# A change to a kernel

A Trainium2 kernel in raw Bass for eight cores. Each change is traced through the code before it is run; then its result is given, and at the end why.

## The inputs

From the reference program:

~~~python
kernel_name = 'mk_cond_seq_d2_seqx_r4_e12c2b'
~~~

The reference program's inputs, by name, type and shape, before any split over the cores:

~~~text
x: float32 [8, 512, 288]
cond_1152: float32 [8, 288]
L0_cond_W_qkv: float32 [288, 864]
L0_cond_b_qkv: float32 [864]
L0_cond_W_proj: float32 [288, 288]
L0_cond_b_proj: float32 [288]
L0_cond_W_fc1: float32 [288, 1152]
L0_cond_b_fc1: float32 [1152]
L0_cond_W_fc2: float32 [1152, 288]
L0_cond_b_fc2: float32 [288]
L0_cond_W_ada: float32 [288, 1728]
L0_cond_b_ada: float32 [1728]
L1_cond_ln1_w: float32 [288]
L1_cond_ln1_b: float32 [288]
L1_cond_wq: float32 [288, 288]
L1_cond_wk: float32 [288, 288]
L1_cond_wv: float32 [288, 288]
L1_cond_wo: float32 [288, 288]
L1_cond_wo_b: float32 [288]
L1_cond_ln2_w: float32 [288]
L1_cond_ln2_b: float32 [288]
L1_cond_fc1_w: float32 [288, 1152]
L1_cond_fc1_b: float32 [1152]
L1_cond_fc2_w: float32 [1152, 288]
L1_cond_fc2_b: float32 [288]
L1_cond_ada_w: float32 [288, 1728]
L1_cond_ada_b: float32 [1728]
~~~

## The kernel

This version passes the check below. Parts that the changes do not touch are left out, as marked.

~~~python
import numpy as np
import concourse.bass as bass
from concourse import mybir
from contextlib import ExitStack
F32 = mybir.dt.float32
F32R = mybir.dt.float32r
ALU = mybir.AluOpType
ACT = mybir.ActivationFunctionType
AX = mybir.AxisListType
CORES, LAYERS = 8, 2
TOK, C, HEADS = 512, 288, 16
HD = C // HEADS
FF = 4 * C
P = 128
TT = TOK // P
HALF = TOK // 2
HT = HALF // P
TAIL = C - 2 * P
CREP = 2 * P + 3 * TAIL
KT_TAIL = 3 * TAIL + 2
FT = FF // P
PAIRS = (FT + 1) // 2
HP = HEADS // 2
SIDE = 64
SLOTS = 3
Q_PARTS = (0, 0, 1)
K_PARTS = (0, 1, 0)
KS = SLOTS * HD
KM = KS + 2
QK_UNITS = (((0, 0, 6), (0, 6, 6)), ((0, 12, 4), (1, 12, 4)), ((1, 0, 6), (1, 6, 6)))
QK_RING = 2
STACKS = ((2, ((0, 0), (0, 1))), (2, ((0, 2), (1, 0))), (2, ((1, 1), (1, 2))), (1, ((0, 0), (0, 1))),
          (1, ((1, 0), (1, 1))), (0, ((0, 0), (0, 1))), (0, ((0, 2), (1, 0))), (0, ((1, 1), (1, 2))))
GROUP = 4
GROUPS = HEADS // GROUP
VW = HD + 1
VPAD = (HEADS - 1) * VW + 32
PER_PAIR = 4
PER_GROUP = 2 * GROUP
NS = 2 * GROUPS * PER_GROUP
AHEAD = 13
BLOCKS = NS // GROUP
MX_RING = 4
W_RING = 3
SCALE = float(HD) ** -0.5
EPS = (1e-6, 1e-5)
(W_QKV0, W_QKV1, W_QKV_TAIL, W_PROJ, W_PROJ_TAIL, W_FC1_0, W_FC1_1, W_FC1_TAIL,
 W_FC2_0, W_FC2_1, W_FC2_2) = range(11)
CHUNKS = 11
TAILS = (W_QKV_TAIL, W_PROJ_TAIL, W_FC1_TAIL)
GATED = {W_PROJ: 0, W_PROJ_TAIL: 0, W_FC2_0: 1, W_FC2_1: 1, W_FC2_2: 1}
FC2_TILES = {W_FC2_0: (0, 4), W_FC2_1: (4, 8), W_FC2_2: (8, 9)}
ADA_ROWS = ((0, 1), (3,), (4,))
ADA_GATE = (None, 2, 5)
def pair_heads(unit, tile, lp):
    which, first, _ = QK_UNITS[unit][tile]
    return which, first // 2 + lp
def stack_of(which, p):
    return next(e for e, (u, ab) in enumerate(STACKS) if any(pair_heads(u, *x) == (which, p) for x in ab))
def schedule():
    steps = [("ada_c",), ("ada_load", 0, 0), ("w_load", 0, 0), ("w_load", 0, 1), ("w_load", 0, 2), ("consts",),
             ("ada_load", 0, 1), ("ada_load", 0, 2), ("b2_load",),
             ("ln", 0, 0, 0), ("w_split", 0, 0), ("w_split", 0, 1), ("w_split", 0, 2),
             ("tr", 0, 0, 0), ("ada_row", 0, 0), ("ada_t", 0, 0), ("mod", 0, 0, 0), ("split", 0, 0, 0), ("ln", 0, 0, 1)]
    steps += qk_steps(0, 0) + v_steps(0, 0) + [("w_load", 0, c) for c in FIRST_LOADS]
    steps += pre_steps(0, 1)[1:] + qk_steps(0, 1)
    steps += [("ada_gate", 0, 2), ("ada_row", 0, 1), ("ada_t", 0, 1), ("ada_row", 0, 2), ("ada_t", 0, 2), ("ada_gate", 0, 5),
              ("b2_gate", 0), ("ada_load", 1, 0)]
    steps += [("w_split", 0, W_PROJ), ("w_split", 0, W_PROJ_TAIL)]
    for layer in range(LAYERS):
        at = attention_steps(layer)
        extra = {t: [] for t in range(-AHEAD, NS)}
        for off, step in first_half_rest(layer):
            extra[off].append(step)
        if layer == 0:
            for off, step in ADA_AT:
                extra[off].append(step)
            for c in range(W_PROJ):
                extra[36 + 4 * c].append(("w_load", 1, c))
                extra[42 + 4 * c].append(("w_split", 1, c))
            for c in FIRST_LOADS:
                extra[58].append(("w_load", 1, c))
        for c, at_load, at_split in LATER_WEIGHTS[layer]:
            if at_load is not None:
                extra[at_load].append(("w_load", layer, c))
            extra[at_split].append(("w_split", layer, c))
        for off, step in early_half(layer):
            extra[EARLY_AT + off].append(step)
        steps.append(("attention", layer))
        for t in range(-AHEAD, NS):
            steps += at[t] + extra[t]
        for t in range(NS, NS + 8):
            steps += at[t]
        steps.append(("attention_end", layer))
        steps += late_steps(layer)
    return steps
def layer_start(layer, chunk):
    return layer == 0 and chunk in (W_QKV0, W_QKV1)
def split_counts(layer, chunk):
    tails = sum(n in TAILS for n in range(chunk + 1))
    return (CHUNKS - len(TAILS)) * layer + chunk + 1 - tails, len(TAILS) * layer + tails
def pre_steps(layer, h):
    return [("ln", 0, layer, h), ("tr", 0, layer, h), ("mod", 0, layer, h), ("split", 0, layer, h)]
def sel_steps(layer, h, unit):
    return [("sel", layer, h, e) for e, (u, _) in enumerate(STACKS) if u == unit]
def qk_steps(layer, h):
    if h == 1:
        return [("qk", layer, h, 2), ("qk_out", layer, h, 2)] + sel_steps(layer, h, 2)
    return ([("qk", layer, h, 2), ("qk", layer, h, 1), ("qk_out", layer, h, 2)] + sel_steps(layer, h, 2)
            + [("qk_out", layer, h, 1), ("qk", layer, h, 0)] + sel_steps(layer, h, 1) + [("qk_out", layer, h, 0)]
            + sel_steps(layer, h, 0))
def first_half_rest(layer):
    at = [(-AHEAD, ("v", layer, HT)), (-AHEAD + 1, ("v_out", layer, HT)), (-AHEAD + 1, ("v", layer, HT + 1)),
          (-AHEAD + 2, ("v_out", layer, HT + 1))]
    t = -AHEAD + 3
    for u in (1, 0):
        at += [(t, ("qk", layer, 1, u)), (t + 1, ("qk_out", layer, 1, u))]
        t += 3
        for step in sel_steps(layer, 1, u):
            at.append((t, step))
            t += 2
    return at
def v_steps(layer, h):
    tiles = [HT * h + i for i in range(HT)]
    return [("v", layer, tt) for tt in tiles] + [("v_out", layer, tt) for tt in tiles]
def early_half(layer):
    at = [(0, ("tro", layer, 0)), (1, ("tro_hi", layer, 0)), (1, ("tro_lo", layer, 0)),
          (3, ("proj", layer, 0)), (4, ("proj", layer, 1)), (5, ("x1", layer, 0)), (6, ("x1", layer, 1)),
          (7, ("ln", 1, layer, 0)), (11, ("tr", 1, layer, 0)), (13, ("mod", 1, layer, 0)), (14, ("split", 1, layer, 0))]
    for u in range(PAIRS):
        at += [(16 + 2 * u, ("fc1", layer, 0, u)), (17 + 2 * u, ("fc1_out", layer, 0, u))]
    return at
def late_steps(layer):
    late = (HT, HT + 1)
    steps = [("gelu", layer, 0), ("tro", layer, 1), ("tro_hi", layer, 1), ("tro_lo", layer, 1)]
    steps += [("hsplit", layer, 0, c) for c in range(3)]
    steps += [("proj", layer, tt) for tt in late] + [("x1", layer, tt) for tt in late]
    steps += [("ln", 1, layer, 1), ("fc2", layer, 0), ("x2", layer, 0), ("tr", 1, layer, 1), ("mod", 1, layer, 1),
              ("split", 1, layer, 1), ("fc2", layer, 1), ("x2", layer, 1)]
    more = layer < LAYERS - 1
    if more:
        steps.append(("ln", 0, layer + 1, 0))
    for u in range(PAIRS + 1):
        if u < PAIRS:
            steps.append(("fc1", layer, 1, u))
        if u >= 1:
            steps.append(("fc1_out", layer, 1, u - 1))
    if more:
        steps += pre_steps(layer + 1, 0)[1:3]
    steps += [("hsplit", layer, 1, c) for c in range(3)]
    if more:
        steps += [pre_steps(layer + 1, 0)[3], ("w_split", layer + 1, W_PROJ), ("w_split", layer + 1, W_PROJ_TAIL),
                  ("w_load", layer + 1, W_FC1_1), ("w_load", layer + 1, W_FC1_TAIL)]
    if more:
        qk = qk_steps(layer + 1, 0)
        steps += [("fc2", layer, HT), ("x2", layer, HT), ("fc2", layer, HT + 1), ("x2", layer, HT + 1)]
        steps += qk[:6] + [("ln", 0, layer + 1, 1)] + qk[6:] + v_steps(layer + 1, 0)
        steps += pre_steps(layer + 1, 1)[1:] + qk_steps(layer + 1, 1)
        steps.append(("w_split", layer + 1, W_FC1_TAIL))
    else:
        steps += [("fc2", layer, tt) for tt in late] + [("x2", layer, tt) for tt in late]
    return steps
def attention_steps(layer):
    at = {t: [] for t in range(-AHEAD, NS + 8)}
    for t in range(-AHEAD, NS):
        if t >= 0:
            at[t].append(("s2", layer, t))
        s = t + AHEAD
        if s < NS:
            at[t].append(("s1", layer, s))
            if s % PER_PAIR == PER_PAIR - 1:
                m = s // PER_PAIR
                at[t + 1].append(("mx_hi", layer, m))
                at[t + 2].append(("mx_lo", layer, m))
                at[t + 3].append(("mx", layer, m))
                at[t + 4].append(("mx_out", layer, m))
    for n in range(BLOCKS):
        at[GROUP * n + 5 if n < BLOCKS - 1 else NS].append(("pv", layer, n))
        if n % 2:
            end = GROUP * n + 6 if n < BLOCKS - 1 else NS
            at[end].append(("o_out", layer, n // 2))
            at[end + 1].append(("ot", layer, n // 2))
            at[end + 2].append(("o_norm", layer, n // 2))
    return at
FIRST_LOADS = (W_PROJ, W_PROJ_TAIL, W_FC1_0)
LATER_WEIGHTS = (
    ((W_FC1_0, None, -10), (W_FC1_1, -11, -2), (W_FC1_TAIL, -11, 0), (W_FC2_0, -8, 8), (W_FC2_1, 2, 16), (W_FC2_2, 3, 24)),
    ((W_FC1_0, None, -12), (W_FC1_1, None, -8), (W_FC2_0, -10, 2), (W_FC2_1, -6, 10), (W_FC2_2, -6, 16)))
EARLY_AT = 38
ADA_AT = ((-8, ("ada_row", 1, 0)), (-7, ("ada_load", 1, 1)), (-6, ("ada_t", 1, 0)), (4, ("ada_gate", 1, 2)),
          (5, ("ada_row", 1, 1)), (6, ("ada_load", 1, 2)), (7, ("ada_t", 1, 1)), (16, ("ada_row", 1, 2)),
          (17, ("ada_gate", 1, 5)), (18, ("ada_t", 1, 2)), (19, ("b2_gate", 1)))
STEPS = schedule()
NBANK = 8
S1_BANKS, S2_BANKS, PV_BANK, LIN_BANKS = (0, 1, 2), (3, 4), 5, (6, 7)
WIDE_BANKS = (6, 7, 0, 1, 2, 3, 4)
BANK = {}
def bank_units():
    had = [0] * NBANK
    turn = {}
    def add(ring, *unit):
        n = turn.get(ring, 0)
        turn[ring] = n + 1
        b = ring[n % len(ring)]
        BANK[unit] = (b, had[b])
        had[b] += 1
    lin = WIDE_BANKS
    for s in STEPS:
        if s[0] == "attention":
            lin = LIN_BANKS
        elif s[0] == "attention_end":
            lin = WIDE_BANKS
        elif s[0] == "s1":
            add(S1_BANKS, *s)
        elif s[0] == "s2":
            add(S2_BANKS, *s)
        elif s[0] == "pv" and s[2] % 2 == 0:
            add((PV_BANK,), "pv", s[1], s[2] // 2)
        elif s[0] == "tr":
            add(lin, "tr_main", *s[1:])
            add(lin, "tr_tail", *s[1:])
        elif s[0] == "tro":
            add(lin, "tro_main", *s[1:])
            add(lin, "tro_tail", *s[1:])
        elif s[0] in ("qk", "sel", "v", "proj", "fc1", "fc2", "ot", "mx", "ada_row", "ada_t", "ada_gate"):
            add(lin, *s)
bank_units()
def two_layers(nc, x_in, cond, mask_in, ident_in, W, out):
    ctx = ExitStack()
    with ctx:
        def sb(name, shape, dt=F32):
            return ctx.enter_context(nc.sbuf_tensor(name, list(shape), dt))
        def sem(name):
            return ctx.enter_context(nc.semaphore(name))
        def sems(name, count):
            return [sem(f"{name}{n}") for n in range(count)]
        w_qkv = sb("w_qkv", (P, 5, 3 * C), F32R)
        w_proj = sb("w_proj", (P, 5, C), F32R)
        w_fc1 = sb("w_fc1", (P, 5, FF), F32R)
        w_fc2 = sb("w_fc2", (P, 2, FT, C), F32R)
        w_stage = sb("w_stage", (P, W_RING, FF))
        q_stack = sb("q_stack", (P, HP, TOK), F32R)
        k_stack = sb("k_stack", (P, HP, TOK), F32R)
        qk_hi = sb("qk_hi", (P, QK_RING, 2, HALF), F32R)
        qk_lo = sb("qk_lo", (P, QK_RING, 2, HALF), F32R)
        sel = sb("sel", (P, 2, 2, 3, P), F32R)
        v_sb = sb("v_sb", (P, TT, VPAD))
        probs = sb("probs", (P, 2, GROUP, TOK))
        o_sb = sb("o_sb", (P, HALF))
        on = sb("on", (P, HT, CREP))
# ... lines 251 to 257 left out
        stats = sb("stats", (P, 2, HT, 6))
        mv = sb("mv", (P, 2, HT, 2))
        veps = sb("veps", (P, 2, HT))
        rstd = sb("rstd", (P, 2, HT))
        neghalf = sb("neghalf", (P, HT))
        mx = sb("mx", (P, MX_RING, 2, 2))
        mx_part = sb("mx_part", (P, MX_RING, 2, 2, 2), F32R)
        mx_rows = hid[0:4, 0, 0:MX_RING, :]
        ident = sb("ident", (P, P))
        lomask = sb("lomask", (P, 1))
        probs_flat = probs[:, :, :, :].rearrange("p a h n -> p (a h n)")
        ada_bufs = [a.rearrange("p (k n) -> p k n", k=3)
                    for a in (probs_flat[:, 0:6 * C], probs_flat[:, 6 * C:12 * C], uf[:, 0:6 * C])]
        def ada_buf(layer, pair):
            return ada_bufs[2 if layer else pair]
        csil = sb("csil", (P, 4, 3))
        csil_bc = sb("csil_bc", (P, 3, P))
        ada_rows = hf[0:2 * 32, :, :].rearrange("p k n -> p (k n)")[:, 0:CREP]
        mod_a = sb("mod_a", (P, LAYERS, 2, 3))
        mod_b = sb("mod_b", (P, LAYERS, 2, 3))
        mod_t = sb("mod_t", (P, 3))
        ln_wb = sb("ln_wb", (P, 4, 3))
        gate = sb("gate", (P, LAYERS, 2, C))
        gate_b2 = sb("gate_b2", (P, LAYERS, C))
        ps_bank = [ctx.enter_context(nc.psum_tensor(f"ps{n}", [P, TOK], F32)) for n in range(NBANK)]
        bank_done, bank_free = sems("bank_done", NBANK), sems("bank_free", NBANK)
        const_in, lomask_in, cond_in, x_in_sem, ln_in = sem("const_in"), sem("lomask_in"), sem("cond_in"), sems("x_in", 2), sem("ln_in")
        zeroed, v_ones, sel_step, sel_set, qk_ones = sem("zeroed"), sem("v_ones"), sem("sel_step"), sem("sel_set"), sem("qk_ones")
        cond_exp, cond_step, ada_in, b2_in = sem("cond_exp"), sem("cond_step"), sems("ada_in", 3), sem("b2_in")
        ada_step, gate_ready = sem("ada_step"), sem("gate_ready")
        w_in, w_gated, w_high, w_low = sems("w_in", W_RING), sem("w_gated"), sem("w_high"), sem("w_low")
        w_tail_step, w_tail = sem("w_tail_step"), sem("w_tail")
        ln_step, rstd_done, xn_ready = sems("ln_step", 2), sems("rstd_done", 2), sems("xn_ready", 2)
        mod_done, hi_done, lo_done = sems("mod_done", 2), sems("hi_done", 2), sems("lo_done", 2)
        qkh_done = sem("qkh_done")
        mx_hi, mx_lo, mx_in = sem("mx_hi"), sem("mx_lo"), sems("mx_in", MX_RING)
        pv_half = sem("pv_half")
        osum_done, on_ready, tro_hi = sem("osum_done"), sem("on_ready"), sem("tro_hi")
        gb_done, gelu_done = sem("gb_done"), sem("gelu_done")
        hid_hi, hid_lo_dve, hid_lo_pool = sem("hid_hi"), sem("hid_lo_dve"), sem("hid_lo_pool")
        stored = sem("stored")
        def wait(eng, s, value):
            if value > 0:
                eng.wait_ge(s, value)
        def bank_to_fill(eng, *unit):
            b, n = BANK[unit]
            wait(eng, bank_free[b], n)
            return ps_bank[b], bank_done[b]
        def bank_filled(eng, *unit):
            b, n = BANK[unit]
            eng.wait_ge(bank_done[b], n + 1)
            return ps_bank[b], bank_free[b]
        def taken_out(eng, *unit):
            b, n = BANK[unit]
            eng.wait_ge(bank_free[b], n + 1)
        def qk_use(layer, h, u):
            units = [s for s in STEPS if s[0] == "qk"]
            return units.index(("qk", layer, h, u))
        def qk_unit_before(n):
            return [s for s in STEPS if s[0] == "qk"][n][1:]
        def last_stack(layer, h, u):
            return ("sel", layer, h, max(e for e, (v, _) in enumerate(STACKS) if v == u))
        def ln_before(n, layer, h):
            norms = [s[1:] for s in STEPS if s[0] == "ln"]
            at = norms.index((n, layer, h))
            return norms[at - 1] if at else None
        def pair_no(layer, m):
            return NS // PER_PAIR * layer + m
        def pv_read(eng, layer, n):
            if n % 2 == 0:
                eng.wait_ge(pv_half, BLOCKS // 2 * layer + n // 2 + 1)
            else:
                bank_filled(eng, "pv", layer, n // 2)
        def weights_ready(eng, layer, chunk):
            main, tail = split_counts(layer, chunk)
            eng.wait_ge(w_low, main)
            eng.wait_ge(w_tail, tail)
# ... lines 335 to 360 left out
        def chunk_in(layer, chunk):
            n = CHUNKS * layer + chunk
            loads = sum(len(chunk_dmas(*divmod(m, CHUNKS))) for m in range(n + 1) if m % W_RING == n % W_RING)
            return w_in[n % W_RING], 16 * loads
        def stage(layer, chunk):
            return w_stage[:, (CHUNKS * layer + chunk) % W_RING, :]
        def qkv_over(eng):
            for tt in range(TT):
                taken_out(eng, "v", 0, tt)
            for h in range(2):
                for u in range(len(QK_UNITS)):
                    taken_out(eng, "qk", 0, h, u)
        block = ctx.enter_context(nc.Block())
        @block.sync
        def _(sp):
# ... lines 376 to 378 left out
            def load_ada(layer, pair):
                cols = slice(2 * C * pair, 2 * C * (pair + 1))
                w, b, buf, landed = W[layer]["ada"], W[layer]["b_ada"], ada_buf(layer, pair), ada_in[2 if layer else pair]
                if layer == 1:
                    before = (0, 2) if pair == 0 else (1, pair - 1)
                    taken_out(sp, "ada_row", *before)
                    if ADA_GATE[before[1]] is not None:
                        taken_out(sp, "ada_gate", before[0], ADA_GATE[before[1]])
                sp.dma_start(buf[:, 0:2, :], w[0:2 * P, cols].rearrange("(k p) n -> p k n", p=P)).then_inc(landed, 16)
                sp.dma_start(buf[0:TAIL, 2, :], w[2 * P:C, cols]).then_inc(landed, 16)
                sp.dma_start(buf[TAIL:TAIL + 1, 2, :], b[cols].rearrange("(o n) -> o n", o=1)).then_inc(landed, 16)
            def load_b2(layer):
                sp.dma_start(gate_b2[:, layer, :], W[layer]["b_fc2"].rearrange("(o n) -> o n", o=1).to_broadcast([P, C])).then_inc(b2_in, 16)
            def load_chunk(layer, chunk):
                n = CHUNKS * layer + chunk
                if n >= W_RING:
                    main, tail = split_counts(*divmod(n - W_RING, CHUNKS))
                    wait(sp, w_low, main)
                    wait(sp, w_tail, tail)
                for cols, rows, src in chunk_dmas(layer, chunk):
                    dst = w_stage[rows, n % W_RING, cols]
                    if src.shape[0] > P:
                        dst, src = dst.rearrange("p (k n) -> p k n", n=C), src.rearrange("(k p) n -> p k n", p=P)
                    sp.dma_start(dst, src).then_inc(w_in[n % W_RING], 16)
            def load_x(h):
                sp.dma_start(x[:, HT * h:HT * (h + 1), :],
                             x_in[0, HALF * h:HALF * (h + 1), :].rearrange("(t p) n -> p t n", p=P)).then_inc(x_in_sem[h], 16)
# ... lines 406 to 438 left out
        def _(pe):
            mm, tr = nc.tensor.matmul, nc.tensor.transpose
            pairs = [(0, 0), (1, 1), (2, 0), (3, 1), (0, 2), (1, 3)]
            def split_products(ps, left, right):
                for i, (a, w) in enumerate(pairs):
                    mm(ps, left(a if left.acts else w), right(w if left.acts else a), start=(i == 0), stop=False)
                return mm(ps, left(4), right(4), start=False, stop=True)
            class Acts:
                def __init__(self, kind, tok):
                    self.tile, self.tok, self.acts = hact[kind], tok, True
                def __call__(self, k):
                    return self.tile[0:P if k < 4 else KT_TAIL, k, self.tok]
            class Weights:
                def __init__(self, tile, cols):
                    self.tile, self.cols, self.acts = tile, cols, False
                def __call__(self, k):
                    return self.tile[0:P if k < 4 else KT_TAIL, k, self.cols]
            def transposes(src, main, tail):
                ps, done = bank_to_fill(pe, *main)
                for f in range(2):
                    for i in range(HT):
                        last = tr(ps[:, HALF * f + P * i:HALF * f + P * (i + 1)], src[:, i, P * f:P * (f + 1)], ident[:, :])
                last.then_inc(done, 1)
                ps, done = bank_to_fill(pe, *tail)
                for i in range(HT):
                    last = tr(ps[0:3 * TAIL, P * i:P * (i + 1)], src[:, i, 2 * P:CREP], ident[:, :])
                last.then_inc(done, 1)
            pe.wait_ge(const_in, 16)
            for step in STEPS:
# ... lines 468 to 492 left out
                elif kind == "ada_t":
# ... lines 494 to 497 left out
                    for f in range(2):
                        tr(ps[:, 64 * f:64 * f + n], ada_rows[0:n, P * f:P * (f + 1)], ident[0:n, 0:n])
                    tr(ps[0:3 * TAIL, 128:128 + n], ada_rows[0:n, 2 * P:CREP], ident[0:n, 0:n]).then_inc(done, 1)
                elif kind == "tr":
                    n, layer, h = args
# ... lines 503 to 566 left out
                elif kind == "pv":
# ... lines 568 to 578 left out
                    for a in range(2):
                        for j in range(GROUP):
                            c0 = VW * (GROUP * (g % GROUPS) + j)
                            last = mm(ps[32 * j:32 * (j + 1), 0:HALF], v_sb[:, 2 * kk + a, c0:c0 + 32],
                                      probs[:, n % 2, j, HALF * a:HALF * (a + 1)],
                                      start=(kk == 0 and a == 0), stop=(kk == 1 and a == 1))
                    last.then_inc(bank_done[PV_BANK] if kk else pv_half, 1)
                elif kind == "ot":
                    layer, g = args
# ... lines 588 to 629 left out
        def _(act):
            fn = nc.scalar.activation
            gelu = (ACT.Gelu_apprx_tanh, ACT.Gelu)
            for step in STEPS:
# ... lines 634 to 705 left out
                elif kind == "mx_hi":
                    layer, m = args
                    no = pair_no(layer, m)
                    taken_out(act, "s1", layer, PER_PAIR * m + PER_PAIR - 1)
                    fn(mx_part[:, no % MX_RING, :, :, 0], mx[:, no % MX_RING, :, :], ACT.Copy).then_inc(mx_hi, 1)
                elif kind == "mx_out":
                    layer, m = args
# ... lines 713 to 732 left out
                elif kind == "o_out":
                    layer, g = args
                    G = 2 * GROUPS * layer + g
                    ps, free = bank_filled(act, "pv", layer, g)
                    if G:
                        bank_filled(act, "ot", *divmod(G - 1, 2 * GROUPS))
                    fn(o_sb[:, :], ps[:, 0:HALF], ACT.Copy).then_inc(free, 1)
                elif kind == "tro_hi":
                    layer, h = args
                    ps, _ = bank_filled(act, "tro_main", layer, h)
                    fn(hact[1][:, 0:2, :].rearrange("p f n -> p (f n)"), ps[:, :], ACT.Copy).then_inc(tro_hi, 1)
                    ps, _ = bank_filled(act, "tro_tail", layer, h)
                    fn(hact[1][0:3 * TAIL, 4, :], ps[0:3 * TAIL, 0:HALF], ACT.Copy).then_inc(tro_hi, 1)
                elif kind == "fc1_out":
                    layer, h, u = args
                    H = 2 * layer + h
                    if u == 0:
# ... lines 750 to 752 left out
                        else:
                            taken_out(act, "ada_row", 1, 2)
                            taken_out(act, "ada_gate", 1, 5)
                    ps, free = bank_filled(act, "fc1", layer, h, u)
                    size = HALF * (min(2 * u + 2, FT) - 2 * u)
                    fn(uf[:, TOK * u:TOK * u + size], ps[:, 0:size], gelu[layer] if h else ACT.Copy).then_inc(free, 1)
                elif kind == "gelu" and args[1] == 0:
                    layer, h = args
                    for u in range(PAIRS):
                        taken_out(act, "fc1", layer, h, u)
                    for c in range(3):
                        part = uf[:, 3 * HALF * c:3 * HALF * (c + 1)]
                        fn(part, part, gelu[layer]).then_inc(gelu_done, 1)
        @block.vector
        def _(dve):
            v = nc.vector
            v.memset(csil[:, :, :], 0.0).then_inc(zeroed, 1)
            v.memset(ln_wb[:, :, :], 0.0).then_inc(zeroed, 1)
            v.memset(neghalf[:, :], -0.5)
            v.memset(mod_a[:, :, :, :], 0.0)
            v.memset(mod_b[:, :, :, :], 0.0)
            v.memset(hact[0][96:P, 4, :].bitcast(F32), 1.0)
            v.memset(hact[1][96:P, 4, :].bitcast(F32), 1.0)
            v.memset(v_sb[:, :, :], 0.0).then_inc(v_ones, 1)
            dve.wait_ge(v_ones, 1)
            def norm(n, layer, h):
                H = 2 * layer + h
                st, avg, src = stats[:, n, :, :], mv[:, n, :, :], x[:, HT * h:HT * (h + 1), :]
                if n == 1:
                    for tt in range(HT * h, HT * (h + 1)):
                        taken_out(dve, "proj", layer, tt)
                elif layer == 0:
                    dve.wait_ge(x_in_sem[h], 16)
                else:
                    for tt in range(HT * h, HT * (h + 1)):
                        taken_out(dve, "fc2", layer - 1, tt)
                for i in range(HT):
                    last = v.bn_stats(st[:, i, :], src[:, i, :])
                last.then_inc(ln_step[n], 1)
                dve.wait_ge(ln_step[n], 3 * H + 1)
                for i in range(HT):
                    last = v.bn_aggr(avg[:, i, :], st[:, i, :])
                last.then_inc(ln_step[n], 1)
                dve.wait_ge(ln_step[n], 3 * H + 2)
                v.tensor_scalar(veps[:, n, :], avg[:, :, 1], EPS[layer], None, ALU.add).then_inc(ln_step[n], 1)
                dve.wait_ge(rstd_done[n], H + 1)
                before = ln_before(n, layer, h)
                if before:
                    bank_filled(dve, "tr_tail", *before)
                for i in range(HT):
                    v.tensor_scalar(xn[:, i, 0:2 * P], src[:, i, 0:2 * P], avg[:, i, 0:1], rstd[:, n, i:i + 1], ALU.subtract, ALU.mult)
                    last = v.tensor_scalar(xn[:, i, 2 * P:CREP].rearrange("p (r n) -> p r n", n=TAIL),
                                           src[:, i, None, 2 * P:C].to_broadcast([P, 3, TAIL]),
                                           avg[:, i, 0:1], rstd[:, n, i:i + 1], ALU.subtract, ALU.mult)
                last.then_inc(xn_ready[n], 1)
            for step in STEPS:
                kind, args = step[0], step[1:]
                if kind == "ada_c":
                    dve.wait_ge(cond_exp, 1)
                    v.tensor_scalar(csil[:, 2, :], csil[:, 1, :], 1.0, None, ALU.add).then_inc(cond_step, 1)
                    dve.wait_ge(cond_step, 1)
                    v.reciprocal(csil[:, 1, :], csil[:, 2, :]).then_inc(cond_step, 1)
# ... lines 815 to 820 left out
                    v.memset(v_sb[:, :, 0:HEADS * VW].rearrange("p t (h d) -> p t h d", d=VW)[:, :, :, HD:VW], 1.0).then_inc(v_ones, 1)
                elif kind == "ada_t":
                    layer, pair = args
                    ps, free = bank_filled(dve, *step)
                    for j, ch in enumerate(ADA_ROWS[pair]):
                        norm_of, is_scale = divmod(ch, 3)
                        dst = (mod_b, mod_a)[is_scale]
                        v.tensor_scalar(dst[:, layer, norm_of, 0:2], ps[:, 0:P].rearrange("p (f n) -> p f n", n=64)[:, :, 32 * j],
                                        float(is_scale), None, ALU.add)
                        last = v.tensor_scalar(dst[0:3 * TAIL, layer, norm_of, 2:3], ps[0:3 * TAIL, P + 32 * j:P + 32 * j + 1],
                                               float(is_scale), None, ALU.add)
                    last.then_inc(free, 1)
                    if layer == 1 and pair != 1:
                        norm_of = pair // 2
                        taken_out(dve, "ada_t", layer, pair)
                        dve.wait_ge(ln_in, 16 * 16)
                        a, b = mod_a[:, layer, norm_of, :], mod_b[:, layer, norm_of, :]
                        wait(dve, ada_step, 3 * norm_of)
                        v.tensor_tensor(mod_t[:, :], a, ln_wb[:, 2 * norm_of + 1, :], ALU.mult).then_inc(ada_step, 1)
                        dve.wait_ge(ada_step, 3 * norm_of + 1)
                        v.tensor_tensor(b, b, mod_t[:, :], ALU.add).then_inc(ada_step, 1)
                        v.tensor_tensor(a, a, ln_wb[:, 2 * norm_of, :], ALU.mult).then_inc(ada_step, 1)
                elif kind == "w_split" and args[1] in TAILS:
                    layer, chunk = args
                    dve.wait_ge(*chunk_in(layer, chunk))
# ... lines 846 to 852 left out
                    if layer and chunk == W_QKV_TAIL:
                        qkv_over(dve)
                    if layer and chunk == W_FC1_TAIL:
                        taken_out(dve, "fc1", 0, 1, PAIRS - 1)
                    if chunk in GATED:
                        dve.wait_ge(gate_ready, layer + 1)
                        v.tensor_tensor(raw, raw, gate[0:rows, layer, 0, :], ALU.mult).then_inc(w_tail_step, 1)
                        dve.wait_ge(w_tail_step, 4 * layer + 2)
                    if rows < KT_TAIL:
                        v.memset(dst[3 * TAIL:KT_TAIL, 4, 0:cols].bitcast(F32), 0.0)
                    v.tensor_copy(dst[0:rows, 4, 0:cols], raw).then_inc(w_tail_step, 1)
                    dve.wait_ge(w_tail_step, 4 * layer + (1, 3, 4)[TAILS.index(chunk)])
                    stacked = dst[0:rows, 4, 0:cols]
                    v.scalar_tensor_tensor(out=stacked, in0=stacked.bitcast(F32), scalar=lomask[0:rows, 0:1], in1=raw,
                                           op0=ALU.mult, op1=ALU.add).then_inc(w_tail, 1)
                elif kind == "ln":
                    norm(*args)
                elif kind == "split":
                    n, layer, h = args
                    H = 2 * layer + h
                    taken_out(dve, "tr_main", *args)
                    taken_out(dve, "tr_tail", *args)
                    if n == 0 and H:
                        before = divmod(H - 1, 2)
                        for tt in range(HT * before[1], HT * (before[1] + 1)):
                            bank_filled(dve, "v", before[0], tt)
                        for u in range(len(QK_UNITS)):
                            bank_filled(dve, "qk", *before, u)
                    tile, whole, r = hact[n], hf, 3 * TAIL
                    v.tensor_copy(tile[:, 0:2, :], whole[:, 0:2, :]).then_inc(hi_done[n], 1)
                    v.tensor_copy(tile[0:r, 4, :], whole[0:r, 2, :]).then_inc(hi_done[n], 1)
# ... lines 884 to 888 left out
                elif kind == "qk_out":
                    layer, h, u = args
                    n = qk_use(layer, h, u)
                    rows = HD * QK_UNITS[u][0][2]
                    ps, free = bank_filled(dve, "qk", layer, h, u)
                    dve.wait_ge(qkh_done, n + 1)
                    v.tensor_tensor(qk_lo[0:rows, n % QK_RING, :, :].rearrange("p b n -> p (b n)"), ps[0:rows, :],
                                    qk_hi[0:rows, n % QK_RING, :, :].rearrange("p b n -> p (b n)").bitcast(F32),
                                    ALU.subtract).then_inc(free, 1)
                elif kind == "sel" and args[2] % 2:
                    layer, h, e = args
                    u, both = STACKS[e]
                    which, p = pair_heads(u, *both[0])
                    if layer:
                        bank_filled(dve, "s2", layer - 1, NS - 1)
                    ps, free = bank_filled(dve, *step)
                    v.tensor_copy((q_stack, k_stack)[which][:, p:p + 2, HALF * h:HALF * (h + 1)],
                                  ps[:, :].rearrange("p (b n) -> p b n", b=2)).then_inc(free, 1)
                elif kind == "s1":
                    layer, s = args
                    m, qt, i = s // PER_PAIR, s // 2 % 2, s % 2
                    no = pair_no(layer, m)
                    ps, free = bank_filled(dve, *step)
                    if s % PER_PAIR == 0:
                        wait(dve, mx_lo, no - MX_RING + 1)
                    v.tensor_reduce(mx[:, no % MX_RING, qt, i:i + 1], ps[:, :], AX.X, ALU.max, negate=True).then_inc(free, 1)
                elif kind == "mx_lo":
                    layer, m = args
# ... lines 917 to 940 left out
                elif kind == "tro_lo":
                    layer, h = args
                    H = 2 * layer + h
                    ps, free = bank_filled(dve, "tro_main", layer, h)
                    dve.wait_ge(tro_hi, 2 * H + 1)
                    v.tensor_tensor(hact[1][:, 2:4, :].rearrange("p f n -> p (f n)"), ps[:, :],
                                    hact[1][:, 0:2, :].rearrange("p f n -> p (f n)").bitcast(F32), ALU.subtract).then_inc(free, 1)
                    ps, free = bank_filled(dve, "tro_tail", layer, h)
                    dve.wait_ge(tro_hi, 2 * H + 2)
                    mid = hact[1][TAIL:2 * TAIL, 4, :]
                    v.tensor_tensor(mid, ps[TAIL:2 * TAIL, 0:HALF], mid.bitcast(F32), ALU.subtract).then_inc(free, 1)
                elif kind in ("x1", "x2"):
# ... lines 953 to 955 left out
                    ps, free = bank_filled(dve, "proj" if kind == "x1" else "fc2", layer, tt)
                    v.tensor_tensor(x[:, tt, :], x[:, tt, :], ps[:, 0:C], ALU.add).then_inc(free, 1)
                elif kind == "hsplit":
                    layer, h, c = args
                    H = 2 * layer + h
# ... lines 961 to 973 left out
        def _(pool):
            g = nc.gpsimd
            g.memset(qk_hi[:, :, :, :].bitcast(F32), 1.0)
            g.memset(qk_lo[:, :, :, :].bitcast(F32), 0.0).then_inc(qk_ones, 1)
            g.memset(sel[:, :, :, :, :].bitcast(F32), 0.0).then_inc(sel_step, 1)
            pool.wait_ge(sel_step, 1)
            pool.wait_ge(const_in, 16)
            ident_pairs = ident[:, 0:6 * HD].rearrange("p (l i d) -> p l i d", l=3, i=2)
            for which, parts in enumerate((Q_PARTS, K_PARTS)):
                for slot, part in enumerate(parts):
                    last = g.tensor_copy(sel[:, which, part, :, :].rearrange("p l (i c) -> p l i c", c=SIDE)[:, :, :, HD * slot:HD * (slot + 1)],
                                         ident_pairs)
            g.tensor_copy(sel[:, 1, 0, :, :].rearrange("p l (i c) -> p l i c", c=SIDE)[:, :, :, KS:KM],
                          ident[:, None, None, P - 1:P].to_broadcast([P, 3, 2, 2])).then_inc(sel_set, 1)
            for step in STEPS:
                kind, args = step[0], step[1:]
                if kind == "b2_gate":
                    layer = args[0]
                    taken_out(pool, "ada_gate", layer, 2)
                    taken_out(pool, "ada_gate", layer, 5)
                    pool.wait_ge(b2_in, 32)
                    g.tensor_tensor(gate_b2[:, layer, :], gate_b2[:, layer, :], gate[:, layer, 1, :], ALU.mult).then_inc(gate_ready, 1)
                elif kind == "w_split" and args[1] not in TAILS:
                    layer, chunk = args
                    main = split_counts(layer, chunk)[0]
# ... lines 999 to 1002 left out
                    if layer and chunk == W_PROJ:
                        taken_out(pool, "proj", 0, TT - 1)
                    if layer and chunk == W_FC1_0:
                        taken_out(pool, "fc1", 0, 1, PAIRS - 1)
                    if layer and chunk == W_FC2_0:
                        taken_out(pool, "fc2", 0, TT - 1)
                    if chunk in FC2_TILES:
                        f0, f1 = FC2_TILES[chunk]
# ... lines 1011 to 1014 left out
                        high, low = w_proj[:, 0:2, :], w_proj[:, 2:4, :]
                    else:
                        dst, cols = (w_qkv, 3 * C) if chunk in (W_QKV0, W_QKV1) else (w_fc1, FF)
                        k = chunk in (W_QKV1, W_FC1_1)
                        raw = raw[:, 0:cols]
                        high, low = dst[:, int(k), :], dst[:, 2 + k, :]
                    if chunk in GATED:
                        pool.wait_ge(gate_ready, layer + 1)
                        gates = gate[:, layer, GATED[chunk]:GATED[chunk] + 1, :].to_broadcast(list(raw.shape))
                        g.tensor_tensor(raw, raw, gates, ALU.mult).then_inc(w_gated, 1)
                        pool.wait_ge(w_gated, 4 * layer + (W_PROJ, W_FC2_0, W_FC2_1, W_FC2_2).index(chunk) + 1)
                    if not layer_start(layer, chunk):
                        g.tensor_copy(high, raw).then_inc(w_high, 1)
                    pool.wait_ge(w_high, main)
                    g.tensor_tensor(low, raw, high.bitcast(F32), ALU.subtract).then_inc(w_low, 1)
                elif kind == "ln":
                    n, layer, h = args
                    pool.wait_ge(ln_step[n], 3 * (2 * layer + h + 1))
                    g.tensor_tensor(rstd[:, n, :], veps[:, n, :], neghalf[:, :], ALU.pow).then_inc(rstd_done[n], 1)
                elif kind == "split" and args[0] == 1:
                    n, layer, h = args
                    pool.wait_ge(xn_ready[1], 2 * layer + h + 1)
                    pool.wait_ge(gate_ready, layer + 1)
                    half = x[:, HT * h:HT * (h + 1), :]
                    g.tensor_tensor(half, half, gate_b2[:, layer:layer + 1, :].to_broadcast([P, HT, C]), ALU.add).then_inc(gb_done, 1)
                elif kind == "hsplit" and args[2] == 1:
                    layer, h, c = args
                    pool.wait_ge(hid_hi, 3 * (2 * layer + h) + c + 1)
                    part = uf[:, 3 * HALF * c:3 * HALF * (c + 1)].rearrange("p (f n) -> p f n", n=HALF)
                    high, low = (hid[:, a, 3 * c:3 * c + 3, :] for a in range(2))
                    g.tensor_tensor(low, part, high.bitcast(F32), ALU.subtract).then_inc(hid_lo_pool, 1)
_INS = ['x', 'cond_1152', 'L0_cond_W_qkv', 'L0_cond_b_qkv', 'L0_cond_W_proj', 'L0_cond_b_proj', 'L0_cond_W_fc1',
# ... lines 1047 to 1050 left out
def kernel(**inputs):
# ... lines 1052 to 1057 left out
    def give(name, a, split=False):
        for core, arrays in enumerate(cores):
            arrays[name] = _np.ascontiguousarray(a[core:core + 1] if split else a)
        shape, kind = cores[0][name].shape, _mybir.dt.from_np(cores[0][name].dtype)
        ap[name] = nc.dram_tensor(name, shape, kind, kind="ExternalInput").ap()
    for name in _INS:
        give(name, _np.asarray(inputs[name]), split=name in ("x", "cond_1152"))
    give("ident_const", _np.eye(P, dtype=_np.float32))
    low_rows = _np.zeros((P, 1), _np.float32)
# ... lines 1067 to 1069 left out
    out = nc.dram_tensor("out_dram", (1, TOK, C), _mybir.dt.float32, kind="ExternalOutput").ap()
    a, b = "L0_cond_", "L1_cond_"
    weights = (
        dict(qkv=[ap[a + "W_qkv"]], b_qkv=ap[a + "b_qkv"], proj=ap[a + "W_proj"], b_proj=ap[a + "b_proj"],
             fc1=ap[a + "W_fc1"], b_fc1=ap[a + "b_fc1"], fc2=ap[a + "W_fc2"], b_fc2=ap[a + "b_fc2"],
             ada=ap[a + "W_ada"], b_ada=ap[a + "b_ada"], ln=[]),
        dict(qkv=[ap[b + "wq"], ap[b + "wk"], ap[b + "wv"]], b_qkv=None, proj=ap[b + "wo"], b_proj=ap[b + "wo_b"],
             fc1=ap[b + "fc1_w"], b_fc1=ap[b + "fc1_b"], fc2=ap[b + "fc2_w"], b_fc2=ap[b + "fc2_b"],
# ... lines 1078 to 1084 left out
~~~

## The check

Each version is built for the chip and then run in the instruction-level simulator with its race detector on. The run must end, and the outputs must be finite and agree with the reference within bounds. A version can fail by a data race, a semaphore race, a deadlock, NaN or inf, wrong values, a read of memory that it has not written, or a refusal by the build. The simulator fills memory that was never written with NaN and refuses most reads of bytes that still belong to an earlier tile.

## Change 1, to the kernel above

~~~diff
--- before.py
+++ after.py
@@ -60,8 +60,8 @@
 def schedule():
     steps = [("ada_c",), ("ada_load", 0, 0), ("w_load", 0, 0), ("w_load", 0, 1), ("w_load", 0, 2), ("consts",),
              ("ada_load", 0, 1), ("ada_load", 0, 2), ("b2_load",),
-             ("ln", 0, 0, 0), ("w_split", 0, 0), ("w_split", 0, 1), ("w_split", 0, 2),
-             ("tr", 0, 0, 0), ("ada_row", 0, 0), ("ada_t", 0, 0), ("mod", 0, 0, 0), ("split", 0, 0, 0), ("ln", 0, 0, 1)]
+             ("ln_stats", 0, 0, 0), ("ln", 0, 0, 0), ("w_split", 0, 0), ("w_split", 0, 1), ("w_split", 0, 2),
+             ("tr", 0, 0, 0), ("ada_row", 0, 0), ("ada_t", 0, 0), ("mod", 0, 0, 0), ("split", 0, 0, 0), ("ln_stats", 0, 0, 1), ("ln", 0, 0, 1)]
     steps += qk_steps(0, 0) + v_steps(0, 0) + [("w_load", 0, c) for c in FIRST_LOADS]
     steps += pre_steps(0, 1)[1:] + qk_steps(0, 1)
     steps += [("ada_gate", 0, 2), ("ada_row", 0, 1), ("ada_t", 0, 1), ("ada_row", 0, 2), ("ada_t", 0, 2), ("ada_gate", 0, 5),
@@ -69,7 +69,7 @@
     steps += [("w_split", 0, W_PROJ), ("w_split", 0, W_PROJ_TAIL)]
     for layer in range(LAYERS):
         at = attention_steps(layer)
-        extra = {t: [] for t in range(-AHEAD, NS)}
+        extra = {t: [] for t in range(-AHEAD, NS + 8)}
         for off, step in first_half_rest(layer):
             extra[off].append(step)
         if layer == 0:
@@ -90,7 +90,7 @@
         for t in range(-AHEAD, NS):
             steps += at[t] + extra[t]
         for t in range(NS, NS + 8):
-            steps += at[t]
+            steps += at[t] + extra[t]
         steps.append(("attention_end", layer))
         steps += late_steps(layer)
     return steps
@@ -124,22 +124,23 @@
     tiles = [HT * h + i for i in range(HT)]
     return [("v", layer, tt) for tt in tiles] + [("v_out", layer, tt) for tt in tiles]
 def early_half(layer):
-    at = [(0, ("tro", layer, 0)), (1, ("tro_hi", layer, 0)), (1, ("tro_lo", layer, 0)),
-          (3, ("proj", layer, 0)), (4, ("proj", layer, 1)), (5, ("x1", layer, 0)), (6, ("x1", layer, 1)),
-          (7, ("ln", 1, layer, 0)), (11, ("tr", 1, layer, 0)), (13, ("mod", 1, layer, 0)), (14, ("split", 1, layer, 0))]
+    at = [(0, ("tro", layer, 0)), (1, ("tro_hi", layer, 0)), (2, ("tro_lo", layer, 0)),
+          (4, ("proj", layer, 0)), (6, ("proj", layer, 1)), (6, ("x1", layer, 0)), (8, ("x1", layer, 1)),
+          (9, ("ln_stats", 1, layer, 0)), (11, ("ln", 1, layer, 0)), (13, ("tr", 1, layer, 0)), (14, ("mod", 1, layer, 0)),
+          (16, ("split", 1, layer, 0))]
     for u in range(PAIRS):
-        at += [(16 + 2 * u, ("fc1", layer, 0, u)), (17 + 2 * u, ("fc1_out", layer, 0, u))]
+        at += [(18 + 2 * u, ("fc1", layer, 0, u)), (19 + 2 * u, ("fc1_out", layer, 0, u))]
     return at
 def late_steps(layer):
     late = (HT, HT + 1)
     steps = [("gelu", layer, 0), ("tro", layer, 1), ("tro_hi", layer, 1), ("tro_lo", layer, 1)]
     steps += [("hsplit", layer, 0, c) for c in range(3)]
     steps += [("proj", layer, tt) for tt in late] + [("x1", layer, tt) for tt in late]
-    steps += [("ln", 1, layer, 1), ("fc2", layer, 0), ("x2", layer, 0), ("tr", 1, layer, 1), ("mod", 1, layer, 1),
+    steps += [("ln_stats", 1, layer, 1), ("ln", 1, layer, 1), ("fc2", layer, 0), ("x2", layer, 0), ("tr", 1, layer, 1), ("mod", 1, layer, 1),
               ("split", 1, layer, 1), ("fc2", layer, 1), ("x2", layer, 1)]
     more = layer < LAYERS - 1
     if more:
-        steps.append(("ln", 0, layer + 1, 0))
+        steps += [("ln_stats", 0, layer + 1, 0), ("ln", 0, layer + 1, 0)]
     for u in range(PAIRS + 1):
         if u < PAIRS:
             steps.append(("fc1", layer, 1, u))
@@ -154,7 +155,7 @@
     if more:
         qk = qk_steps(layer + 1, 0)
         steps += [("fc2", layer, HT), ("x2", layer, HT), ("fc2", layer, HT + 1), ("x2", layer, HT + 1)]
-        steps += qk[:6] + [("ln", 0, layer + 1, 1)] + qk[6:] + v_steps(layer + 1, 0)
+        steps += qk[:6] + [("ln_stats", 0, layer + 1, 1), ("ln", 0, layer + 1, 1)] + qk[6:] + v_steps(layer + 1, 0)
         steps += pre_steps(layer + 1, 1)[1:] + qk_steps(layer + 1, 1)
         steps.append(("w_split", layer + 1, W_FC1_TAIL))
     else:
@@ -210,9 +211,9 @@
             lin = LIN_BANKS
         elif s[0] == "attention_end":
             lin = WIDE_BANKS
-        elif s[0] == "s1":
+        elif s[0] in ("s1", "ot"):
             add(S1_BANKS, *s)
-        elif s[0] == "s2":
+        elif s[0] in ("s2", "mx"):
             add(S2_BANKS, *s)
         elif s[0] == "pv" and s[2] % 2 == 0:
             add((PV_BANK,), "pv", s[1], s[2] // 2)
@@ -222,7 +223,7 @@
         elif s[0] == "tro":
             add(lin, "tro_main", *s[1:])
             add(lin, "tro_tail", *s[1:])
-        elif s[0] in ("qk", "sel", "v", "proj", "fc1", "fc2", "ot", "mx", "ada_row", "ada_t", "ada_gate"):
+        elif s[0] in ("qk", "sel", "v", "proj", "fc1", "fc2", "ada_row", "ada_t", "ada_gate"):
             add(lin, *s)
 bank_units()
 def two_layers(nc, x_in, cond, mask_in, ident_in, W, out):
@@ -775,7 +776,7 @@
             v.memset(hact[1][96:P, 4, :].bitcast(F32), 1.0)
             v.memset(v_sb[:, :, :], 0.0).then_inc(v_ones, 1)
             dve.wait_ge(v_ones, 1)
-            def norm(n, layer, h):
+            def norm_stats(n, layer, h):
                 H = 2 * layer + h
                 st, avg, src = stats[:, n, :, :], mv[:, n, :, :], x[:, HT * h:HT * (h + 1), :]
                 if n == 1:
@@ -795,6 +796,9 @@
                 last.then_inc(ln_step[n], 1)
                 dve.wait_ge(ln_step[n], 3 * H + 2)
                 v.tensor_scalar(veps[:, n, :], avg[:, :, 1], EPS[layer], None, ALU.add).then_inc(ln_step[n], 1)
+            def norm(n, layer, h):
+                H = 2 * layer + h
+                avg, src = mv[:, n, :, :], x[:, HT * h:HT * (h + 1), :]
                 dve.wait_ge(rstd_done[n], H + 1)
                 before = ln_before(n, layer, h)
                 if before:
@@ -865,6 +869,8 @@
                     stacked = dst[0:rows, 4, 0:cols]
                     v.scalar_tensor_tensor(out=stacked, in0=stacked.bitcast(F32), scalar=lomask[0:rows, 0:1], in1=raw,
                                            op0=ALU.mult, op1=ALU.add).then_inc(w_tail, 1)
+                elif kind == "ln_stats":
+                    norm_stats(*args)
                 elif kind == "ln":
                     norm(*args)
                 elif kind == "split":
@@ -1027,7 +1033,7 @@
                         g.tensor_copy(high, raw).then_inc(w_high, 1)
                     pool.wait_ge(w_high, main)
                     g.tensor_tensor(low, raw, high.bitcast(F32), ALU.subtract).then_inc(w_low, 1)
-                elif kind == "ln":
+                elif kind == "ln_stats":
                     n, layer, h = args
                     pool.wait_ge(ln_step[n], 3 * (2 * layer + h + 1))
                     g.tensor_tensor(rstd[:, n, :], veps[:, n, :], neghalf[:, :], ALU.pow).then_inc(rstd_done[n], 1)
~~~

### Trace

1. Hunks, in order.
 - `schedule()`: a step `ln_stats` is put before each `("ln", 0, 0, h)`.
 - `extra` gains the keys 64..71, and the drain loop adds `extra[t]`.
 - `early_half`: offsets move (tro_lo 1→2, proj 3,4→4,6, x1 5,6→6,8, ln_stats 9, ln 7→11, tr 11→13, mod 13→14, split 14→16, fc1 16+2u→18+2u).
 - `late_steps`: `ln_stats` is put before its three `ln`.
 - `bank_units`: `ot` moves from the linear ring to banks 0,1,2; `mx` moves to banks 3,4.
 - `norm` is cut into `norm_stats` (stats, mv, veps, ln_step) and `norm` (xn, xn_ready).
 - The Pool power on `rstd` now runs at `ln_stats`.

2. Does every `ln` have its `ln_stats`? The `ln` steps come from `schedule` (two), `early_half` (one per layer) and `late_steps` (1,l,1; 0,l+1,0; 0,l+1,1). All are paired. `pre_steps` still begins with `ln`, yet its uses are `[1:]`, `[1:3]` and `[3]`, which skip it. So no `norm` waits on `rstd_done` without a Pool producer.

3. Semaphore counts. `norm_stats` gives three `ln_step[n]` increments: 3H+1, 3H+2, 3H+3. Pool waits for 3(H+1). `norm` waits `rstd_done[n]` ≥ H+1. For n=1 the H order is 0,1,2,3 (early then late in each layer); for n=0 it is (0,0),(0,1),(1,0),(1,1). The counts match.

4. Does the split let `rstd`, `mv` or `veps` be overwritten between stats and use? Only n=1, early half, has a gap: `ln_stats` at 38+9=47, `ln` at 49. The next n=1 stats is in `late_steps`, after 49. Slots are indexed by n, so n=0 cannot touch them. For H+1, Pool's write to `rstd` follows DVE increments that come after `norm` H in the strict FIFO DVE queue. The `norm` reads of mv come after the wait on `rstd_done`, itself caused by ln_step 3H+3, so the same-engine read-after-write is covered. Closed.

5. Does the name split lose a variable? New `norm` defines `H`, `avg` and `src`; `st` is used only in `norm_stats`, which keeps its own definition. `x` is read at `ln` after `ln_stats` waited for `x_in_sem`, `proj` or `fc2` to be taken out, on the same engine. No x1 or x2 for that half falls between 47 and 49: x1 runs at 44 and 46. Closed.

6. Is `extra` long enough? FT=9 and PAIRS=5. The last fc1 is 38+18+8=64 and its fc1_out 65. The keys reach 71, and the second loop emits them. At 64 the PE does pv 15 and then fc1 unit 4; at 65 it does ot 7; ACT does o_out at 64 and fc1_out at 65.

7. Fc1 units now spill past the last s2. Can `tro_hi` of half 1 overwrite `hact[1]` while fc1 of half 0 reads it? On ACT, `gelu(layer,0)` comes first in `late_steps`, and it does `taken_out(act, "fc1", layer, h, u)` for all five units. `tro_hi` follows on the same queue, and `tro_lo` waits for `tro_hi`. Closed.

8. Early order. tro 38, tro_hi 39, tro_lo 40, proj 42 and 44, x1 44 (after the proj in the list) and 46. The last first-half o_norm is n=7: 4·7+8=36, before 38. Linear banks 6,7: tro takes two, both freed by tro_lo at 40; the two proj units follow, freed at 44 and 46; tr at 51 takes two; fc1 starts at 56 after split at 54. Split waits for both tr units to be taken out. `hact[1]` is rewritten by split only after the stats waited for proj. No other linear unit lies past 38 in the attention: ada ends by 19 and sel by 4.

9. The bank move of `ot`: can PE and DVE wait in a ring? Within a step the list is mx, s2, s1, pv, then ot. For n=1: pv at 9, o_out 10, ot 11, o_norm 12. The banks run s1(t=9), s1(10), s1(11), ot(11): ot reuses the bank of s1(9), freed by the DVE reduce of step 9. Then s1(12) and s1(13) come, and s1 of step 14 waits for o_norm at DVE step 12. DVE before that needs s1 up to step 12, already issued. Last s1 is at t=50; the last ot at 65 then waits only for an older ot's o_norm. No cycle.

10. The bank move of `mx`: pair m ends at t=4m−10, so mx is at 4m−7 and mx_out at 4m−6; s2 for the pair starts at 4m for even m and at 4m−2 for odd m. m=0 at −7 takes bank 3, m=1 at −3 bank 4, s2(0) bank 3 after mx_out at −6. At t=1 mx 2 comes before s2(1) and takes bank 4, freed at −2; s2(1) takes bank 3 after the exponential of s2(0). s2(2) takes bank 4 and needs mx_out 2, which ACT has at step 2 ahead of s2(2), since it was appended earlier. The middle case repeats: s2(t+1) waits for mx_out at t+1, ahead of it on ACT. The last mx is m=15 at 53. No cycle appears; the bodies of s2 and mx on PE and ACT are left out.

11. Are the bank counters still safe when a bank has several kinds of use? `had[b]` counts across all rings, and `bank_to_fill` waits `bank_free[b]` ≥ n before use n. An increment of use n+1 needs `bank_done` of that use, which needs the earlier release, so increments form a chain. Two engines never hold one bank at once, which the Trainium skill's PSUM page would otherwise count as a collision. `attention_end` to the wide ring uses the same counters.

12. Did any guard lean on the old rings? `mx_hi` rewrites `mx_part` after s1 of pair m+4, which PE issues at 4m+6, later than mx m at 4m−7; the skill's TensorE page says matmuls complete in program order. `o_out` waits explicitly for the previous ot. Whether the unseen o_norm and mx_out bodies name banks directly cannot be read; the printed helpers use `BANK`. Sizes fit: ot carries one [128,256] tile, within a 2 KiB bank.

13. No fault stands. The riskiest access is s2 reusing the bank of mx, closed by `wait(eng, bank_free[b], n)` with mx_out ahead of s2 on ACT. The forecast is a pass, with residual doubt for the omitted bodies.

Verdict before the run: it passes the check (chance of passing: 89 in 100).

### Result

The version passed the check.

## Why change 1 passed

A near version failed with a data race:

~~~text
PsumBankConflict: PSUM bank conflict (core 0): DVE READ(ps7) and the earlier PE WRITE(ps7) both use PSUM bank 7, partitions 0-31, and nothing orders them: the earlier instruction is PE instruction #315 and engine DVE is only synchronized with PE instructions through #313.
Prior Instruction I-813 :  PE Matmult out=[dt.float32@ps7_set+384:[[512, 4], [1, 128]]] in=[dt.float32@ident_set:[[128, 128], [1, 128]], dt.float32@mx_part_set+12:[[32, 128], [1, 4]]] start_tensor_calc=True stop_tensor_calc=True is_transpose=True tile_size=(128, 32) tile_position=(0, 0)  update:S[bank_done8]++1
[cut]
~~~

From that version to this one (the hunks that bear on the fault; 2 others are left out):

~~~diff
--- before.py
+++ after.py
@@ -188,11 +188,11 @@
     ((W_FC1_0, None, -10), (W_FC1_1, -11, -2), (W_FC1_TAIL, -11, 0), (W_FC2_0, -8, 8), (W_FC2_1, 2, 16), (W_FC2_2, 3, 24)),
     ((W_FC1_0, None, -12), (W_FC1_1, None, -8), (W_FC2_0, -10, 2), (W_FC2_1, -6, 10), (W_FC2_2, -6, 16)))
-EARLY_AT = 35
+EARLY_AT = 38
 ADA_AT = ((-8, ("ada_row", 1, 0)), (-7, ("ada_load", 1, 1)), (-6, ("ada_t", 1, 0)), (4, ("ada_gate", 1, 2)),
           (5, ("ada_row", 1, 1)), (6, ("ada_load", 1, 2)), (7, ("ada_t", 1, 1)), (16, ("ada_row", 1, 2)),
           (17, ("ada_gate", 1, 5)), (18, ("ada_t", 1, 2)), (19, ("b2_gate", 1)))
 STEPS = schedule()
-NBANK = 9
-S1_BANKS, S2_BANKS, PV_BANK, LIN_BANKS, OT_BANK, MX_BANK = (0, 1), (2, 3), 4, (5, 6), 7, 8
+NBANK = 8
+S1_BANKS, S2_BANKS, PV_BANK, LIN_BANKS = (0, 1, 2), (3, 4), 5, (6, 7)
 WIDE_BANKS = (6, 7, 0, 1, 2, 3, 4)
 BANK = {}
@@ -212,14 +212,10 @@
         elif s[0] == "attention_end":
             lin = WIDE_BANKS
-        elif s[0] == "s1":
+        elif s[0] in ("s1", "ot"):
             add(S1_BANKS, *s)
-        elif s[0] == "s2":
+        elif s[0] in ("s2", "mx"):
             add(S2_BANKS, *s)
         elif s[0] == "pv" and s[2] % 2 == 0:
             add((PV_BANK,), "pv", s[1], s[2] // 2)
-        elif s[0] == "mx":
-            add((MX_BANK,), *s)
-        elif s[0] == "ot":
-            add((OT_BANK,), *s)
         elif s[0] == "tr":
             add(lin, "tr_main", *s[1:])
@@ -285,6 +281,5 @@
         gate = sb("gate", (P, LAYERS, 2, C))
         gate_b2 = sb("gate_b2", (P, LAYERS, C))
-        ps_bank = [ctx.enter_context(nc.psum_tensor(f"ps{n}", [P, TOK], F32)) for n in range(NBANK - 1)]
-        ps_bank.append(ps_bank[OT_BANK][:, HALF:TOK])
+        ps_bank = [ctx.enter_context(nc.psum_tensor(f"ps{n}", [P, TOK], F32)) for n in range(NBANK)]
         bank_done, bank_free = sems("bank_done", NBANK), sems("bank_free", NBANK)
         const_in, lomask_in, cond_in, x_in_sem, ln_in = sem("const_in"), sem("lomask_in"), sem("cond_in"), sems("x_in", 2), sem("ln_in")
~~~

The place most open to breakage is the move of `ot` and `mx` into rings that also serve `s1` and `s2`. The rule, from the Trainium skill's PSUM page and the message, is that TensorE and VectorE must be ordered per bank and quadrant, even at disjoint columns.

The near version had `ps_bank.append(ps_bank[OT_BANK][:, HALF:TOK])`. Its bank 8 was the upper half of `ps7`, but had its own `bank_done` and `bank_free`. For its bank, an `mx` fill waited only for earlier `mx` uses, so that wait did not tie it to a reader of `ot` in the same `ps7`. The message shows that: the write is at `ps7_set+384` and updates `bank_done8`, while DVE reads `ps7`, ordered only through #313.

The DVE instruction is not printed; likely it is `o_norm`. Offset 12 of `mx_part` is ring slot 1, `qt` 1; one `mx` of that slot, m=5, falls at step 13, and `o_norm` of the first `ot` at step 12.

Here `ps_bank` is eight separate tensors with one semaphore pair each. `add(S1_BANKS, *s)` and `add(S2_BANKS, *s)` count every use of a bank in one `had[b]`, and `wait(eng, bank_free[b], n)` holds PE until the previous user has released it. Steps 9 and 10 of the trace run the new order without a cycle.

On a chip. No chip run of this version is shown, and a pass in the simulator leaves that open.

The trace in hindsight. The forecast was right. Step 11 decided it: one counter per bank across all kinds of use; steps 9 and 10 cover deadlock.

Step 9 is false where it says "the last ot at 65 then waits only for an older ot's o_norm". After `s1` at 48, 49 and 50, the `ot` units at 51, 59 and 65 take the banks of those three. The last one's ring wait is therefore for the reduce of the `s1` at 50, and the conclusion of no cycle stands.

Step 12's "[128,256] tile" rests on the left-out `ot` body. Step 10 relies on the left-out `mx_out` and `s2` bodies to release their banks. The pass settles these doubts for the simulator only.

To carry over. When PSUM units move between rings, check that each physical bank has exactly one use counter and one semaphore pair, since two halves of a bank with separate semaphores can leave a TensorE write unordered with a VectorE read. Then run the shared ring by hand for a wait on a later release.
